# A change to a kernel

A Trainium2 kernel in Tile. Each change is traced through the code before it is run; then its result is given, and at the end why.

## The inputs

From the reference program:

~~~python
kernel_name = 'mk_gnn_resnorm_d2_gnn_r8_e5a633'
~~~

The reference program's inputs, by name, type and shape:

~~~text
x: float32 [6250, 256]
src: int32 [100000]
dst: int32 [100000]
L0_gnn_weight: float32 [512, 256]
L0_gnn_bias: float32 [256]
L1_gnn_W_gc: float32 [256, 256]
L1_gnn_b_gc: float32 [256]
L1_gnn_W_res: float32 [256, 256]
L1_gnn_b_res: float32 [256]
L1_gnn_Wg: float32 [256, 64]
L1_gnn_bg: float32 [64]
L1_gnn_w1: float32 [64, 256, 512]
L1_gnn_b1: float32 [64, 512]
L1_gnn_w2: float32 [64, 512, 256]
L1_gnn_b2: float32 [64, 256]
L1_gnn_gamma: float32 [256]
L1_gnn_beta: float32 [256]
~~~

## The kernel

This version passes the check below. Parts that the changes do not touch are left out, as marked.

~~~python
from contextlib import ExitStack
import concourse.bass as bass
import concourse.tile as tile
from concourse import mybir
from concourse.bass import ds
from concourse.masks import make_identity
from concourse._compat import with_exitstack
F32 = mybir.dt.float32
F16 = mybir.dt.float16
BF16 = mybir.dt.bfloat16
I32 = mybir.dt.int32
AF = mybir.ActivationFunctionType
OP = mybir.AluOpType
AX = mybir.AxisListType
PSUM = bass.MemoryType.PSUM
DRAM = bass.MemoryType.DRAM
P = 128
N = 6250
D = 256
E = 100000
H = 512
NEXP = 64
CAP = 1024
EPS = 1e-5
NT = (N + P - 1) // P
NCH = (E + P - 1) // P
ETAIL = E - (NCH - 1) * P
NPAD = NT * P
ACH, DCH = 200, 264
DENSE, EDGE, MORE = 448, 384, 368
ND = (EDGE + MORE + P - 1) // P
DWIN = 10
DMAXG = 8
NACC = NPAD + P
WROWS = 2 * P
NWIDE = NEXP + (2 * N - NEXP * (P + 1)) // WROWS
BPE = CAP // P
NBLK = NEXP * BPE
WSTATIC = 28
NSTATIC = 44
RB = 7
OHB = 4
RBUF = (4, 6)
SECOND = {"x1": 2, "pT": 1, "t2": 2, "pB": 1, "pC": 1}
DX = D + NEXP
LAYER = {"xw": 3, "xb": 3, "po": 2, "o": 5, "rv": 2, "h3": 2}
FIRST = 64
OUTSIDE = float(1 << 20)
def rows(t):
    return min(P, N - t * P)
def edge_groups(c0, c1, width, most):
    groups = []
    while c0 < c1:
# ... lines 54 to 63 left out
AGRP = edge_groups(0, ACH, DWIN, DMAXG)
DGRP = AGRP + edge_groups(ACH, DCH, DWIN, DMAXG)
FINE = 24
GGRP = edge_groups(DCH, NCH - FINE, P, 16) + edge_groups(NCH - FINE, NCH, P, 4)
AT_ONCE = max(i for i, (_, g) in enumerate(GGRP) if g >= 7)
# ... lines 69 to 81 left out
TLAST, GNEED = tile_groups()
NG = NCH - DCH
class Steps:
    def __init__(self):
        self.now, self.queue, self.n = 0, [], 0
    def after(self, steps, fn):
        self.n += 1
        self.queue.append((self.now + steps, self.n, fn))
    def advance(self):
        self.now += 1
        while True:
            due = sorted((q for q in self.queue if q[0] <= self.now), key=lambda q: q[:2])
            if not due:
                return
            self.queue.remove(due[0])
            due[0][2]()
    def drain(self):
        while self.queue:
            self.advance()
class Track:
    def __init__(self, items, begin, end):
        self.items, self.n, self.done, self.begin, self.end = iter(items), len(items), 0, begin, end
    def at(self, step):
        due = self.n if step >= self.end else self.n * max(0, step + 1 - self.begin) // (self.end - self.begin)
        while self.done < due:
            next(self.items)()
            self.done += 1
# ... lines 109 to 131 left out
):
    nc = tc.nc
    def inclusive_sums(pool, start, n, tag):
        cur, step = start, 1
        while step < n:
            nxt = pool.tile([P, n], F32, name=f"{tag}_{step}")
            nc.vector.tensor_copy(nxt[:, :step], cur[:, :step])
            nc.vector.tensor_add(nxt[:, step:], cur[:, step:], cur[:, : n - step])
            cur, step = nxt, 2 * step
        return cur
    def ceil_div_p(pool, res, v, shape, tag):
        i = pool.tile(shape, I32, name=f"{tag}_i")
        nc.vector.tensor_scalar(i, v, float(P - 1), None, op0=OP.add)
        nc.vector.tensor_single_scalar(i, i, 7, op=OP.arith_shift_right)
        nc.vector.tensor_copy(res, i)
    dram = ctx.enter_context(tc.tile_pool(name="dram", bufs=1, space=DRAM))
    const = ctx.enter_context(tc.tile_pool(name="const", bufs=1))
    x3_rows = dram.tile([NPAD, 3, D], BF16, name="x3_rows")
    xw_rows = dram.tile([NPAD, D], F32, name="xw_rows")
    h3_rows = dram.tile([NPAD, 2, 3, P], BF16, name="h3_rows")
    x1_rows = dram.tile([NPAD, D], F32, name="x1_rows")
    xx_tok = dram.tile([NPAD, D], F32, name="xx_tok")
    core = dram.tile([2 * NPAD, D], F32, name="core")
    ident = const.tile([P, P], F32, name="ident")
    make_identity(nc, ident)
    iota_p = const.tile([P, 1], F32, name="iota_p")
    nc.gpsimd.iota(iota_p, pattern=[[0, 1]], base=0, channel_multiplier=1,
                   allow_small_or_imprecise_dtypes=True)
    iota_row = const.tile([P, P], F32, name="iota_row")
    nc.gpsimd.iota(iota_row, pattern=[[1, P]], base=0, channel_multiplier=0,
                   allow_small_or_imprecise_dtypes=True)
    eps_col = const.tile([P, 1], F32, name="eps_col")
    nc.vector.memset(eps_col, EPS)
    ones = const.tile([P, P], F32, name="ones")
    nc.vector.memset(ones, 1.0)
    gpctx = ExitStack()
    gp = gpctx.enter_context(tc.tile_pool(name="gp", bufs=1, side="right"))
    acc = gp.tile([P, 2, NACC], F32, name="acc")
    deg = gp.tile([P, NT], F32, name="deg")
    hist = gp.tile([P, NT], F32, name="hist")
    rsq_in = gp.tile([P, NT], F32, name="rsq_in")
    keep = gpctx.enter_context(tc.tile_pool(name="keep", bufs=1, side="right"))
    sound = keep.tile([P, 1], F32, name="sound")
    doubt = keep.tile([P, 1], F32, name="doubt")
    with ExitStack() as gctx:
        ep = gctx.enter_context(tc.tile_pool(name="ep", bufs=1))
        src_i = ep.tile([P, NCH], I32, name="src_i")
        nc.sync.dma_start(src_i, src_t)
        adj_pool = gctx.enter_context(tc.tile_pool(name="adj_pool", bufs=1))
        adj_a = adj_pool.tile([P, NT, DENSE], BF16, name="adj_a")
        adj_b = adj_pool.tile([P, NT, MORE], BF16, name="adj_b")
        ep1ctx = ExitStack()
        ep1 = ep1ctx.enter_context(tc.tile_pool(name="ep1", bufs=1))
        iota_h = ep1.tile([P, DWIN * NT], F16, name="iota_h")
        iota_bf = ep.tile([P, P], BF16, name="iota_bf")
        iota_lo = ep.tile([P, P, OHB], BF16, name="iota_lo")
        iota_hi = ep1.tile([P, NT, OHB], BF16, name="iota_hi")
# ... lines 189 to 196 left out
        ones_bf = ep.tile([P, 1], BF16, name="ones_bf")
        nc.vector.memset(ones_bf, 1.0)
        bias0_b = ep1.tile([P, D], F32, name="bias0_b")
        nc.scalar.dma_start(bias0_b, bass.AP(tensor=L0_gnn_bias.tensor, offset=L0_gnn_bias.offset,
                                             ap=[[0, P], [1, D]]))
        w0 = ep1.tile([P, 4, D], F32, name="w0")
        nc.scalar.dma_start(w0, L0_gnn_weight.rearrange("(k p) n -> p k n", p=P))
        rel = ep.tile([P, NCH], F32, name="rel")
        ngp = (NG + OHB - 1) // OHB * OHB
        near = ep.tile([P, ngp], BF16, name="near")
        nlh = (NCH + OHB - 1) // OHB * OHB
        lo = ep1.tile([P, nlh], BF16, name="lo")
        hi = ep1.tile([P, nlh], BF16, name="hi")
        ng = len(DGRP) + len(GGRP)
        base_i = ep.tile([1, ng], I32, name="base_i")
        wlo = ep1.tile([P, ng], F32, name="wlo")
        whi = ep1.tile([P, ng], F32, name="whi")
        extra = ep.tile([1, 2], I32, name="extra")
        nothing = ep1.tile([P, 512], F32, name="nothing")
# ... lines 216 to 224 left out
        with tc.tile_pool(name="pl", bufs=1) as pl, tc.tile_pool(name="pps", bufs=1, space=PSUM) as pps:
            dst_i = pl.tile([P, NCH], I32, name="dst_i")
            nc.sync.dma_start(dst_i, dst_t)
            dst_f = pl.tile([P, NCH], F32, name="dst_f")
            need = pl.tile([P, len(GGRP)], F32, name="need")
# ... lines 230 to 236 left out
            upmost = pl.tile([P, P], F32, name="upmost")
            nc.vector.tensor_scalar(upmost, ones, iota_p, None, op0=OP.is_gt)
            nc.vector.tensor_copy(dst_f, dst_i)
            pfirst = pps.tile([P, 2, 512], F32, name="pfirst")
# ... lines 241 to 244 left out
            first = pl.tile([P, NCH], F32, name="first")
            nc.vector.tensor_copy(first.rearrange("p (k c) -> p k c", k=2), pfirst[:, :, :half])
            base = pl.tile([P, NCH], F32, name="base")
            late = pl.tile([P, DCH], F32, name="late")
# ... lines 249 to 255 left out
            gbase = pl.tile([P, ng], F32, name="gbase")
            of_gathered = [r for r in runs if r[0] >= len(DGRP)]
            of_counted = [r for r in runs if r[0] < len(DGRP)]
            def bases(some):
                for i, c0, col, g, n in some:
                    gv = first[:, c0 : c0 + n * g].rearrange("p (n g) -> p n g", g=g)
                    nc.vector.tensor_copy(base[:, col : col + n * g].rearrange("p (n g) -> p n g", g=g),
                                          gv[:, :, 0:1].to_broadcast([P, n, g]))
            def group_bases(some):
                for i, c0, col, g, n in some:
                    nc.vector.tensor_copy(gbase[:, i : i + n],
                                          base[:, col : col + n * g].rearrange("p (n g) -> p g n", g=g)[:, 0, :])
# ... lines 268 to 270 left out
            wdst = pl.tile([P, ng], I32, name="wdst")
            wtmp = pl.tile([P, ng], I32, name="wtmp")
# ... lines 273 to 283 left out
            bad = pl.tile([P, 4], F32, name="bad")
            least = pl.tile([P, len(DGRP)], F32, name="least")
# ... lines 286 to 295 left out
            out_w = pl.tile([P, NCH], F32, name="out_w")
# ... lines 297 to 299 left out
            real = pl.tile([P, 1], F32, name="real")
# ... lines 301 to 306 left out
            hi_i = pl.tile([P, NCH], I32, name="hi_i")
# ... lines 308 to 311 left out
            lo_i = pl.tile([P, NCH], I32, name="lo_i")
# ... lines 313 to 322 left out
        def gather_rows(r, table, index):
            nc.gpsimd.indirect_dma_start(out=r, out_offset=None, in_=table,
                                         in_offset=bass.IndirectOffsetOnAxis(ap=index, axis=0))
        def group_sums(steps, sums, pt, j, turned=None, lag=(3, 5)):
            def turn():
                for h in range(2):
                    nc.tensor.transpose(pt[:, h, :], sums[:, h * P : (h + 1) * P], ident)
                if turned is not None:
                    turned()
            def add():
                b = nc.vector.value_load(base_i[0:1, j : j + 1], min_val=0, max_val=N - 1)
                a = acc[:, :, ds(b, P)]
                nc.vector.tensor_add(a, a, pt)
            steps.after(lag[0], turn)
            steps.after(lag[1], add)
        def near4(pool, c0):
            oh = pool.tile([P, P, OHB], BF16, name="oh4")
            nc.vector.tensor_tensor(oh, iota_lo, near[:, None, c0 : c0 + OHB].to_broadcast([P, P, OHB]), op=OP.is_equal)
            return oh
        def dense_product(steps, psd, parts, side, windows):
            pd = {(h, w): psd.tile([P, b - a], F32, name=f"pd{h}{w}") for h in range(2) for w, (_, a, b, _) in enumerate(windows)}
            nxt = []
            def one(t, half):
                while half == 0 and len(nxt) < 3 and t + len(nxt) < NT:
                    nxt.append(parts(t + len(nxt)))
                x3 = nxt[0]
                for k in range(3 * half, 3 * half + 3):
                    s, h = divmod(k, 2)
                    for w, (adj, a, b, _) in enumerate(windows):
                        nc.tensor.matmul(pd[h, w], side(x3, s, h), adj[:, t, a:b], start=(t == 0 and s == 0),
                                         stop=(t == NT - 1 and s == 2))
                if half:
                    nxt.pop(0)
            def add():
                for (h, w), v in pd.items():
                    _, a, b, to = windows[w]
                    to = acc[:, h, to : to + b - a]
                    nc.vector.tensor_add(to, to, v)
            return [lambda t=t, k=k: one(t, k) for t in range(NT) for k in range(2)] + [lambda: steps.after(1, add)]
        def clear_sums():
            with tc.For_i(0, trips[1], 1) as t:
                one = ones[:, None, :].to_broadcast([P, 2, P])
                nc.vector.tensor_sub(acc[:, :, ds(t * P, P)], one, one)
        def any_order(table, counts):
            with ExitStack() as c:
                wk = c.enter_context(tc.tile_pool(name="wkx", bufs=2))
                ps = c.enter_context(tc.tile_pool(name="psx", bufs=2, space=PSUM))
                with tc.For_i(0, trips[0], 1) as ch:
                    si = wk.tile([P, 1], I32, name="si")
                    nc.vector.tensor_copy(si, src_i[:, ds(ch, 1)])
                    di = wk.tile([P, 1], I32, name="di")
                    nc.sync.dma_start(di, dst_t[:, ds(ch, 1)])
                    to = wk.tile([P, 1], F32, name="to")
                    nc.vector.tensor_copy(to, di)
                    if counts:
                        r = wk.tile([P, D], F32, name="r")
                        gather_rows(r, table, si[:, 0:1])
                    else:
                        r3 = wk.tile([P, 2, 3, P], BF16, name="r3")
                        gather_rows(r3.rearrange("p h s c -> p (h s c)"), table.rearrange("n h s c -> n (h s c)"),
                                    si[:, 0:1])
                        r = wk.tile([P, D], F32, name="r")
# ... lines 385 to 388 left out
                    for w0_ in range(0, NPAD, P):
                        tw = wk.tile([P, 1], F32, name="tw")
                        nc.vector.tensor_scalar(tw, to, float(-w0_), None, op0=OP.add)
                        oh = wk.tile([P, P], F32, name="ohx")
                        nc.vector.tensor_scalar(oh, iota_row, tw, None, op0=OP.is_equal)
                        px = ps.tile([P, 2, P], F32, name="px")
# ... lines 395 to 398 left out
                        if counts:
                            pc = ps.tile([P, NT], F32, name="pc")
# ... lines 401 to 406 left out
        def held(free, name):
            while not free[name]:
                yield 1
            free[name] -= 1
        def layer1(wk, ps, row, agg, rdeg, rsq_out, free, used=None, ready=None, begin=None):
            yield from held(free, "xw")
            xw = wk.tile([P, D], F32, name="xw", bufs=LAYER["xw"])
# ... lines 414 to 416 left out
            xb = wk.tile([P, D], F32, name="xb", bufs=LAYER["xb"])
# ... lines 418 to 424 left out
            po = ps.tile([P, D], F32, name="po1", bufs=LAYER["po"])
# ... lines 426 to 431 left out
            o = wk.tile([P, D], F32, name="o", bufs=LAYER["o"])
# ... lines 433 to 437 left out
            sm = wk.tile([P, 2], F32, name="sm", bufs=6)
            ss, sd = sm[:, 0:1], sm[:, 1:2]
            junk = wk.tile([P, D], F32, name="junk", bufs=2)
# ... lines 441 to 446 left out
            bn = wk.tile([P, 6], F32, name="bn", bufs=4)
            nc.vector.bn_stats(bn, o)
            mv = wk.tile([P, 2], F32, name="mv", bufs=4)
# ... lines 450 to 459 left out
            h3 = wk.tile([P, 2, 3, P], BF16, name="h3", bufs=LAYER["h3"])
# ... lines 461 to 465 left out
            rv = wk.tile([P, 2, P], F32, name="rv", bufs=LAYER["rv"])
            nc.vector.scalar_tensor_tensor(rv, ov, rsq_out, part[0], op0=OP.mult, op1=OP.subtract)
            free["o"] += 1
            yield 1
            nc.scalar.copy(part[1], rv)
            yield 1
            nc.vector.tensor_sub(part[2], rv, part[1])
# ... lines 473 to 476 left out
        def staged(steps, gen):
            def go():
                wait = next(gen, None)
                if wait is not None:
                    steps.after(wait, go)
            go()
        with ExitStack() as c:
            wk = c.enter_context(tc.tile_pool(name="wkg", bufs=2))
            ps1 = c.enter_context(tc.tile_pool(name="ps1", bufs=1, space=PSUM))
            ps2 = c.enter_context(tc.tile_pool(name="ps2", bufs=2, space=PSUM))
# ... lines 487 to 491 left out
            rsq_out = wk.tile([P, NT], F32, name="rsq_out", bufs=1)
            rdegs = wk.tile([P, NT], F32, name="rdegs", bufs=1)
# ... lines 494 to 497 left out
            def edge_rows(pool, ch, dt):
                oh = pool.tile([P, P], dt, name="oh")
                r = rel[:, ch : ch + 1]
                if dt == F32 and ch % 2 and ch - DCH > 12:
                    nc.vector.tensor_scalar(oh, iota_row, r, None, op0=OP.is_equal)
                else:
                    nc.scalar.activation(oh, iota_row, AF.Abs, bias=r, scale=-1.0)
                    nc.scalar.activation(oh, oh, AF.Relu, bias=ones[:, 0:1], scale=-1.0)
                return oh
            def group_end(g_, po):
                j = len(DGRP) + g_
                lag = (1, 1, 3, 5, 5, 6) if g_ < AT_ONCE else (0,) * 6
                sums = wk.tile([P, D + 1], F32, name="sums")
                pt = ps1.tile([P, 3, P], F32, name="pt")
                def turned():
                    ohw = wk.tile([P, P], F32, name="ohw", bufs=2)
                    nc.vector.tensor_scalar(ohw, iota_row, wlo[:, j : j + 1], None, op0=OP.is_equal)
                    ohn = wk.tile([P, NT], F32, name="ohn", bufs=2)
                    nc.vector.tensor_scalar(ohn, iota_row[:, :NT], whi[:, j : j + 1], sums[:, D:],
                                            op0=OP.is_equal, op1=OP.mult)
                    def count():
                        nc.tensor.matmul(pt[:, 2, :NT], ohw, ohn, start=True, stop=True)
                    if lag[0]:
                        steps.after(lag[0], count)
                    else:
                        count()
                steps.after(lag[1], lambda: nc.scalar.copy(sums, po))
                group_sums(steps, sums, pt[:, :2, :], j, turned, lag[2:4])
                steps.after(lag[4], lambda: nc.vector.tensor_add(deg, deg, pt[:, 2, :NT]))
                steps.after(lag[5], lambda: complete.__setitem__(0, g_))
            def gathered():
                ahead = 4
                ready = []
                def more_rows(ch):
                    if ch >= NCH:
                        return
                    i = ch - DCH
                    if ch < xch:
                        ready.append(edge_rows(ohf, ch, F32))
                    else:
                        if i % OHB == 0 or near_now[0] is None:
                            near_now[0] = near4(ohp, i - i % OHB)
                        ready.append(near_now[0][:, :, i % OHB])
                near_now = [None]
                with tc.tile_pool(name="stf", bufs=1, side="right") as stf, \
                        tc.tile_pool(name="ohf", bufs=6, side="right") as ohf:
                    bufs_f = [stf.tile([P, D + 1], F32, name=f"rows{i}") for i in range(7)]
# ... lines 545 to 548 left out
                    for g_, (c0, g) in enumerate(GGRP[:xgrp]):
                        po = ps2.tile([P, D + 1], F32, name="po")
# ... lines 551 to 561 left out
                for g_, (c0, g) in enumerate(GGRP):
                    if g_ < xgrp:
                        continue
                    po = ps2.tile([P, D + 1], F32, name="po")
# ... lines 566 to 577 left out
            def three(wx, t0):
                n = min(2, NT - t0)
                nodes = slice(t0 * P, (t0 + n) * P)
                xt = wx.tile([P, 2, D], F32, name="xt")
                x3 = wx.tile([P, 2, 3, D], BF16, name="x3")
                v = xt[:, :n, :]
                nc.sync.dma_start(v, x[nodes, :].rearrange("(t p) c -> p t c", p=P))
                yield 4
                nc.scalar.copy(x3[:, :n, 0, :], v)
                yield 1
                nc.vector.tensor_sub(v, v, x3[:, :n, 0, :])
                yield 1
                nc.scalar.copy(x3[:, :n, 1, :], v)
                yield 1
                nc.vector.tensor_sub(x3[:, :n, 2, :], v, x3[:, :n, 1, :])
                yield 1
                nc.sync.dma_start(x3_rows[nodes].rearrange("(t p) s c -> p t s c", p=P), x3[:, :n])
            def own(wx, psx, t):
                row = slice(t * P, (t + 1) * P)
                tt = wx.tile([P, 2, P], F32, name="tt")
                nc.sync.dma_start(tt, xtv[:, :, row])
                yield 4
                po = psx.tile([P, D], F32, name="px")
# ... lines 601 to 603 left out
                xw = wx.tile([P, D], F32, name="xwo")
                nc.scalar.copy(xw, po)
                yield 2
                nc.sync.dma_start(xw_rows[row, :], xw)
            def low_rows(ohc, c0):
                ohl = ohc.tile([P, P, OHB], BF16, name="ohl")
                nc.vector.tensor_tensor(ohl, iota_lo, lo[:, None, c0 : c0 + OHB].to_broadcast([P, P, OHB]),
                                        op=OP.is_equal)
                return ohl
            def high_rows(pool, c0):
                ohh = pool.tile([P, NT, OHB], BF16, name="ohh")
                nc.vector.tensor_tensor(ohh, iota_hi, hi[:, None, c0 : c0 + OHB].to_broadcast([P, NT, OHB]),
                                        op=OP.is_equal)
                return ohh
            ph, n_by_source = [None], [0]
            def by_source(low, high):
                nc.tensor.matmul(ph[0], low, high, start=(n_by_source[0] == 0), stop=(n_by_source[0] == NCH - 1))
                n_by_source[0] += 1
            def counts(ohc, psa):
# ... lines 623 to 626 left out
                lows, places, pa = {}, {}, [None]
                def prepare(ch):
                    if ch >= DCH:
                        return
                    if ch % OHB == 0:
                        lows[ch] = low_rows(ohc, ch), high_rows(ohc, ch)
                    oha = ohc.tile([P, NT * DWIN], BF16, name="oha", bufs=4)
                    nc.vector.tensor_scalar(oha, iota_h, rel[:, ch : ch + 1], None, op0=OP.is_equal)
                    places[ch] = oha
                def add(j, pa):
                    adj, most = (adj_a, DENSE - DWIN) if j < len(AGRP) else (adj_b, MORE - DWIN)
                    b = nc.vector.value_load(base_i[0:1, j : j + 1], min_val=0, max_val=most)
                    a = adj[:, :, ds(b, 1)]
                    nc.vector.tensor_add(a, a, pa[:, :, 0:1])
                    b = nc.scalar.value_load(base_i[0:1, j : j + 1], min_val=0, max_val=most)
                    nc.scalar.copy(adj[:, :, ds(b + 1, DWIN - 1)], pa[:, :, 1:])
                def one(ch):
                    for k in range(0, 3) if ch == 0 else (2,):
                        prepare(ch + k)
                    j, first, last = where[ch]
                    if first:
                        pa[0] = psa[0].tile([P, NT, DWIN], F32, name="pa")
                    low, high = (v[:, :, ch % OHB] for v in lows[ch - ch % OHB])
                    nc.tensor.matmul(pa[0].rearrange("p t w -> p (t w)"), low, places.pop(ch), start=first, stop=last)
                    by_source(low, high)
                    if last:
                        steps.after(2, lambda pa=pa[0]: add(j, pa))
                return [lambda ch=ch: one(ch) for ch in range(DCH)]
            def sources():
                made = {}
                def prepare(c0):
                    if c0 < NCH:
                        ohh = high_rows(ohp, c0)
                        ohs = ohp.tile([P, P, OHB], BF16, name="ohs")
                        nc.vector.tensor_tensor(ohs, iota_lo, lo[:, None, c0 : c0 + OHB].to_broadcast([P, P, OHB]),
                                                op=OP.is_equal)
                        made[c0] = ohs, ohh
                def one(c0):
                    for k in (0, 1) if c0 == DCH else (1,):
                        prepare(c0 + k * OHB)
                    ohs, ohh = made.pop(c0)
                    for k in range(min(OHB, NCH - c0)):
                        by_source(ohs[:, :, k], ohh[:, :, k])
                return [lambda c0=c0: one(c0) for c0 in range(DCH, NCH, OHB)]
            def by_destination(psg):
                pieces = [(adj_a, d, min(P, DENSE - d), d // P) for d in range(0, DENSE, P)]
                pieces += [(adj_b, d - EDGE, min(P, EDGE + MORE - d), d // P) for d in range(EDGE, EDGE + MORE, P)]
                pg = psg.tile([P, len(pieces)], F32, name="pg")
                def some(w, t0, t1):
                    adj, a, n, _ = pieces[w]
                    for t in range(t0, t1):
                        nc.tensor.matmul(pg[:n, w : w + 1], adj[:, t, a : a + n], ones_bf,
                                         start=(t == 0), stop=(t == NT - 1))
                def add():
                    for w, (_, _, n, t) in enumerate(pieces):
                        a = deg[:n, t : t + 1]
                        nc.vector.tensor_add(a, a, pg[:n, w : w + 1])
                return [lambda w=w, t0=t0: some(w, t0, min(t0 + 7, NT)) for w in range(len(pieces))
                        for t0 in range(0, NT, 7)] + [lambda: steps.after(2, add)]
            def out_degrees(ph, psf):
                nc.vector.tensor_copy(hist, ph)
                over = wk.tile([P, 2], F32, name="over", bufs=1)
# ... lines 689 to 691 left out
                pf = psf.tile([P, 1], F32, name="pf")
# ... lines 693 to 700 left out
            def first_layer(t, wl, psl):
# ... lines 702 to 705 left out
                def begin():
                    passed[0] += 1
                    nc.vector.tensor_scalar_max(rdeg, deg[:, t : t + 1], 1.0)
                    nc.vector.reciprocal(rdeg, rdeg)
                staged(steps, layer1(wl, psl, row, lambda k: acc[:, k, row], rdeg, rsq_out[:, t : t + 1], free,
                                     lambda: nc.scalar.copy(acc[:, :, row],
                                                            nothing[:, : 2 * P].rearrange("p (h c) -> p h c", h=2)),
                                     lambda: TLAST[t] <= complete[0] and passed[0] == turn, begin))
            passed = [0, 0]
            X_END, A_END, END = 44, 262, 320
            DA_END, DB_END, B_GAP = 386, 476, 3.8
            with tc.manual_schedule(engines=ordered), ExitStack() as c1:
                cx, ca, cb, hold, cd, cg = (ExitStack() for _ in range(6))
                wx3 = cx.enter_context(tc.tile_pool(name="wx3", bufs=7))
# ... lines 720 to 728 left out
                def dense(end, adj, n, to):
                    psd = cd.enter_context(tc.tile_pool(name="psd", bufs=1, space=PSUM, side="right"))
                    xd = cd.enter_context(tc.tile_pool(name="xd", bufs=4, side="right"))
                    def parts(t):
                        x3 = xd.tile([P, 3, D], BF16, name="x3d")
                        nc.sync.dma_start(x3, x3_rows[t * P : (t + 1) * P])
                        return x3
                    return Track(dense_product(steps, psd, parts, lambda x3, s, h: x3[:, s, h * P : (h + 1) * P],
                                               [(adj, 0, n, to)]), steps.now + 1, end)
                def work(i):
                    nonlocal due, wl, psl, ohp, dense_done
                    if i == X_END + 9:
                        cx.close()
                        st = c1.enter_context(tc.tile_pool(name="st", bufs=1))
                        for k in range(nbuf):
                            bufs.append(st.tile([P, 3 * D + 1], BF16, name=f"rows3{k}"))
                            nc.vector.memset(bufs[k][:, 3 * D :], 1.0)
                        ohp = c1.enter_context(tc.tile_pool(name="ohp", bufs=3))
                        psh = hold.enter_context(tc.tile_pool(name="psh", bufs=1, space=PSUM))
                        ph[0] = psh.tile([P, NT], F32, name="ph")
                        ohc = hold.enter_context(tc.tile_pool(name="ohc", bufs=3))
                        psx = ca.enter_context(tc.tile_pool(name="psx1", bufs=1, space=PSUM))
                        psa[0] = ca.enter_context(tc.tile_pool(name="psa", bufs=3, space=PSUM))
                        wx = ca.enter_context(tc.tile_pool(name="wx", bufs=3))
# ... lines 753 to 758 left out
                    if i == A_END:
                        ca.close()
                        psa[0] = cb.enter_context(tc.tile_pool(name="psb", bufs=2, space=PSUM))
                        tracks.append(dense(DA_END, adj_a, DENSE, 0))
                    if i == END:
                        cb.close()
                        with tc.tile_pool(name="psf", bufs=1, space=PSUM) as psf:
                            out_degrees(ph[0], psf)
                        hold.close()
                        wl = c1.enter_context(tc.tile_pool(name="wl", bufs=2))
                        psl = c1.enter_context(tc.tile_pool(name="psl", bufs=1, space=PSUM))
                        psg = cg.enter_context(tc.tile_pool(name="psg", bufs=1, space=PSUM))
# ... lines 771 to 790 left out
                while True:
                    work(i)
                    if i == END + 40:
                        for k, n in enumerate((NCH, NT)):
                            trips.append(nc.values_load(extra[0:1, k : k + 1], min_val=0, max_val=n))
                    if i < NG - 1:
                        next(rows_of_g)
# ... lines 798 to 809 left out
        with ExitStack() as c:
            wk = c.enter_context(tc.tile_pool(name="wkr", bufs=1))
            ps = c.enter_context(tc.tile_pool(name="psr", bufs=1, space=PSUM))
            with tc.For_i(0, trips[1], 1) as t:
                agg = wk.tile([P, 2, P], F32, name="agg")
                nc.vector.tensor_copy(agg, acc[:, :, ds(t * P, P)])
                a = acc[:, :, ds(t * P, P)]
                nc.vector.tensor_sub(a, agg, agg)
                rdeg = wk.tile([P, 2], F32, name="rdeg")
                nc.vector.tensor_copy(rdeg[:, 0:1], deg[:, ds(t, 1)])
                nc.vector.tensor_copy(rdeg[:, 1:2], hist[:, ds(t, 1)])
                nc.vector.tensor_scalar_max(rdeg, rdeg, 1.0)
                nc.scalar.activation(rdeg[:, 1:2], rdeg[:, 1:2], AF.Sqrt)
                nc.vector.reciprocal(rdeg, rdeg)
                for _ in layer1(wk, ps, ds(t * P, P), lambda k: agg[:, k, :], rdeg[:, 0:1], rdeg[:, 1:2], dict(LAYER)):
                    pass
        ep1ctx.close()
        rt = gctx.enter_context(tc.tile_pool(name="rt", bufs=1))
        keep2 = gpctx.enter_context(tc.tile_pool(name="keep2", bufs=1, side="right"))
        top = keep2.tile([P, 2, NT], F32, name="top")
        sofar = keep2.tile([P, NEXP], BF16, name="sofar")
        nc.vector.memset(sofar, 0.0)
        table = keep2.tile([P, 2, NBLK], F32, name="table")
        zero = rt.tile([P, D], F32, name="zero")
        nc.vector.memset(zero, 0.0)
        wg = rt.tile([P, 2, NEXP], F32, name="wg")
        nc.scalar.dma_start(wg, L1_gnn_Wg.rearrange("(k p) n -> p k n", p=P))
        wide = []
        for n, w in (("wres", L1_gnn_W_res), ("wgc", L1_gnn_W_gc)):
            wt = rt.tile([P, 2, DX], F32, name=n)
# ... lines 840 to 842 left out
        bcol = rt.tile([P, 2, 2], F32, name="bcol")
        for i, v in enumerate((L1_gnn_b_gc, L1_gnn_b_res)):
            nc.scalar.dma_start(bcol[:, i, :], v.rearrange("(k p) -> p k", p=P))
        bias3 = rt.tile([3, DX], BF16, name="bias3")
        def widen(wk, ps):
            for w in wide:
                for k in range(2):
                    pn = ps.tile([P, 2, P], F32, name="pT")
# ... lines 851 to 853 left out
                    wt = wk.tile([P, 2, P], F32, name="t2", bufs=SECOND["t2"])
                    nc.scalar.copy(wt, pn)
                    yield 1
                    pc = ps.tile([P, NEXP], F32, name="pC")
                    for h in range(2):
                        nc.tensor.matmul(pc, wt[:, h, :], wg[:, h, :], start=(h == 0), stop=(h == 1))
                    yield 1
                    nc.scalar.copy(w[:, k, D:], pc)
            nc.vector.tensor_add(bcol[:, 0, :], bcol[:, 0, :], bcol[:, 1, :])
            brow = [wk.tile([P, DX], F32, name="xl")[:1, :] for _ in range(2)]
# ... lines 864 to 868 left out
            pc = ps.tile([P, NEXP], F32, name="pC")
# ... lines 870 to 875 left out
            parts = wk.tile([P, 2, NBLK], BF16, name="blk", bufs=3).rearrange("p s n -> p (s n)")[:1, :]
# ... lines 877 to 883 left out
        enum = rt.tile([P, NEXP], F32, name="enum")
        nc.vector.tensor_scalar(enum, iota_row[:, :NEXP], float(-NEXP), None, op0=OP.add)
        upper = rt.tile([P, P], BF16, name="upper")
        nc.vector.tensor_scalar(upper, iota_row, iota_p, None, op0=OP.is_gt)
        full_bf = rt.tile([P, P], BF16, name="full_bf")
        nc.vector.memset(full_bf, 1.0)
        iota_b = rt.tile([P, NBLK], F16, name="iota_b")
        nc.gpsimd.iota(iota_b, pattern=[[1, NBLK]], base=1, channel_multiplier=0,
                       allow_small_or_imprecise_dtypes=True)
        tile_no = rt.tile([P, NT], F32, name="tile_no")
        nc.gpsimd.iota(tile_no, pattern=[[1, NT]], base=0, channel_multiplier=0,
                       allow_small_or_imprecise_dtypes=True)
        live = rt.tile([P, NT], F32, name="live")
        nc.vector.memset(live, 1.0)
        nc.vector.tensor_scalar(live[:, NT - 1 :], iota_p, float(rows(NT - 1)), None, op0=OP.is_lt)
        twice = rt.tile([P, 2], F32, name="twice")
        for s in range(2):
            nc.vector.tensor_scalar(twice[:, s : s + 1], iota_p, 2.0, float(s + 1), op0=OP.mult, op1=OP.add)
        def mixed(*lists):
            lists = [list(v) for v in lists]
            while any(lists):
                for v in lists:
                    if v:
                        v.pop(0)()
        def layer2(wk, ps, pq, row, agg, rsq, top_t, last, number, free, waiting, to_table, ready=None):
            vec = nc.vector
            yield from held(free, "x1")
            x1 = wk.tile([P, D], F32, name="x1", bufs=SECOND["x1"])
# ... lines 912 to 914 left out
            pn = ps.tile([P, 2, P], F32, name="pT")
# ... lines 916 to 920 left out
            t2 = wk.tile([P, 2, P], F32, name="t2", bufs=SECOND["t2"])
# ... lines 922 to 925 left out
            pr = pq.tile([P, DX], F32, name="pR")
# ... lines 927 to 931 left out
            pg = pq.tile([P, DX], F32, name="pG")
# ... lines 933 to 936 left out
            xl = wk.tile([P, DX], F32, name="xl")
# ... lines 938 to 940 left out
            sel = wk.tile([P, 2, NEXP], BF16, name="sel", bufs=3)
            at = wk.tile([P, 2], F32, name="at", bufs=3)
            tmp = wk.tile([P, NEXP], F32, name="tmp")
            both = wk.tile([P, NEXP], BF16, name="both")
            place = wk.tile([P, 2], F32, name="place", bufs=3)
# ... lines 946 to 959 left out
            if last is not None:
                first.append(lambda: vec.tensor_scalar(place, place, last, None, op0=OP.mult))
            mixed(first, *([waiting.pop(0)] if waiting else []))
            free["pB"] += 1
            nc.sync.dma_start(xx_tok[row, :], xl[:, :D])
            yield 5
            yield from held(free, "pC")
            pc = ps.tile([P, NEXP], F32, name="pC")
# ... lines 968 to 970 left out
            rank = wk.tile([P, 2, NEXP], F32, name="rank")
            slot = wk.tile([P, 2], F32, name="slot")
            pi = wk.tile([P, 2], I32, name="pi")
            ij = wk.tile([P, 2, 2], I32, name="ij")
            fj = wk.tile([P, 2, 2], F32, name="fj")
            blk = wk.tile([P, 2, NBLK], BF16, name="blk", bufs=3)
            rw = wk.tile([P, 2, P], BF16, name="rw", bufs=3)
# ... lines 978 to 999 left out
            rs = wk.tile([P, 2, 2, P], BF16, name="rs", bufs=3)
# ... lines 1001 to 1005 left out
        with ExitStack() as c:
            st = c.enter_context(tc.tile_pool(name="st2", bufs=1))
            ohg = c.enter_context(tc.tile_pool(name="ohg2", bufs=4))
            wk = c.enter_context(tc.tile_pool(name="wkg2", bufs=2))
            ps1 = c.enter_context(tc.tile_pool(name="ps3", bufs=1, space=PSUM))
            both_po = ps1.tile([P, 2, 2, P], F32, name="both_po")
            nbuf, ng2 = 12, NCH - DCH
            bufs = [st.tile([P, 2, 3, P], BF16, name=f"rows3{i}") for i in range(nbuf)]
# ... lines 1014 to 1016 left out
            def gathered3():
                ready = [near4(ohg, 0), near4(ohg, OHB)]
                for g_, (c0, g) in enumerate(GGRP):
                    po = both_po[:, g_ % 2, :, :]
                    for ch in range(c0, c0 + g):
# ... lines 1022 to 1032 left out
                        if ch == c0 + g - 1:
                            sums = wk.tile([P, D], F32, name="sums")
                            lag = (1, 3, 5, 6) if g_ < AT_ONCE else (0, 0, 0, 0)
                            steps.after(lag[0], lambda po=po, sums=sums: nc.scalar.copy(sums, po.rearrange("p h c -> p (h c)")))
                            pt = ps1.tile([P, 2, P], F32, name="pt")
# ... lines 1038 to 1040 left out
            def parts3(t):
                x3 = wk.tile([P, 2, 3, P], BF16, name="x3", bufs=5)
                nc.sync.dma_start(x3, h3_rows[t * P : (t + 1) * P])
                return x3
            D2_END = 116
            T_GAP = (ng2 - D2_END - 12) / NT
            with tc.manual_schedule(engines=ordered), ExitStack() as c2:
                cd = ExitStack()
                psd = cd.enter_context(tc.tile_pool(name="psd2", bufs=1, space=PSUM))
# ... lines 1050 to 1053 left out
                def to_table(pairs):
                    for rw, blk in pairs:
                        for i in range(2):
                            nc.tensor.matmul(pw[i], rw[:, i, :], blk, start=not made, stop=(len(made) == 2 * NT - 1))
                        made.append(rw)
                rows_of_g = gathered3()
                i, t, due = 0, 0, 0.0
                while i < ng2 or len(made) < 2 * NT or steps.queue:
# ... lines 1062 to 1064 left out
                    if i == D2_END + 3:
                        cd.close()
                        psq = c2.enter_context(tc.tile_pool(name="psq", bufs=1, space=PSUM))
                        psw = c2.enter_context(tc.tile_pool(name="psw", bufs=1, space=PSUM))
                        pw += [psw.tile([P, NBLK], F32, name=f"pw{k}") for k in range(2)]
# ... lines 1070 to 1092 left out
        with ExitStack() as c:
            wk = c.enter_context(tc.tile_pool(name="wkr2", bufs=1))
            ps = c.enter_context(tc.tile_pool(name="psr2", bufs=1, space=PSUM))
            with tc.For_i(0, trips[1], 1) as t:
                agg = wk.tile([P, 2, P], F32, name="agg")
                nc.vector.tensor_copy(agg, acc[:, :, ds(t * P, P)])
                col = wk.tile([P, 4], F32, name="col")
                for k, v in enumerate((rsq_in, live, tile_no)):
                    nc.vector.tensor_copy(col[:, k : k + 1], v[:, ds(t, 1)])
                best = wk.tile([P, 2], F32, name="best")
                def add_table(pairs):
                    pw = [ps.tile([P, NBLK], F32, name=f"pw{i}") for i in range(2)]
                    for s, (rw, blk) in enumerate(pairs):
                        for i in range(2):
                            nc.tensor.matmul(pw[i], rw[:, i, :], blk, start=(s == 0), stop=(s == 1))
                    for i in range(2):
                        nc.vector.tensor_add(table[:, i, :], table[:, i, :], pw[i])
# ... lines 1110 to 1114 left out
    route = ctx.enter_context(tc.tile_pool(name="route", bufs=1))
    gate1 = route.tile([P, NT], F32, name="gate1")
    gate2 = route.tile([P, NT], F32, name="gate2")
    take = route.tile([P, NBLK + 2], I32, name="take")
    give = route.tile([P, NBLK + 2], I32, name="give")
    unit_exp = route.tile([1, 2, P], I32, name="unit_exp")
    unit_blk = route.tile([1, 2, P], I32, name="unit_blk")
    b1c = route.tile([P, 2, 4, P], F32, name="b1c")
    more = route.tile([1, 2], I32, name="more")
    with ExitStack() as c:
        rp = c.enter_context(tc.tile_pool(name="rp", bufs=1))
        wk = c.enter_context(tc.tile_pool(name="wkr", bufs=3))
        ps = c.enter_context(tc.tile_pool(name="psr", bufs=1, space=PSUM))
        b1s = rp.tile([NEXP, H], F32, name="b1s")
        nc.sync.dma_start(b1s, L1_gnn_b1)
        ex = rp.tile([P, NT], F32, name="ex")
# ... lines 1131 to 1135 left out
        every = rp.tile([P, P], BF16, name="every")
        nc.vector.memset(every, 1.0)
        ptot = ps.tile([P, NEXP], F32, name="ptot")
        nc.tensor.matmul(ptot, every, sofar, start=True, stop=True)
        kept = rp.tile([P, NEXP], F32, name="kept")
        nc.vector.tensor_scalar_min(kept, ptot, float(CAP))
        nblk = rp.tile([P, NEXP], F32, name="nblk")
        ceil_div_p(rp, nblk, kept, [P, NEXP], "nblk")
        units = rp.tile([P, 2, NEXP], F32, name="units")
        half = rp.tile([P, NEXP], I32, name="half")
# ... lines 1146 to 1150 left out
        place = rp.tile([P, 2, NEXP], F32, name="place")
# ... lines 1152 to 1160 left out
        which = rp.tile([P, NBLK], F32, name="which")
# ... lines 1162 to 1167 left out
        none = rp.tile([P, NBLK], F32, name="none")
# ... lines 1169 to 1171 left out
        for k in range(2):
            le = wk.tile([P, NEXP], F32, name="le")
            nc.vector.tensor_scalar(le, upto[k], iota_p, None, op0=OP.is_le)
            eb = wk.tile([P, 1], F32, name="eb")
            nc.vector.tensor_reduce(eb, le, AX.X, OP.add)
            beyond = wk.tile([P, 1], F32, name="beyond")
            nc.vector.tensor_scalar(beyond, eb, float(NEXP), None, op0=OP.is_ge)
            nc.vector.tensor_scalar_min(eb, eb, float(NEXP - 1))
            pe = ps.tile([P, 3, P], F32, name="pe")
# ... lines 1181 to 1183 left out
            ub = wk.tile([P, NEXP], F32, name="ub")
            nc.vector.tensor_mul(ub, le, place[:, k, :])
            fb = wk.tile([P, 1], F32, name="fb")
# ... lines 1187 to 1194 left out
            ebt = wk.tile([NEXP, P], F32, name="ebt")
            nc.vector.tensor_copy(ebt, pe[:NEXP, 1, :])
            pb1 = ps.tile([P, 4, P], F32, name="pb")
# ... lines 1198 to 1201 left out
    xx_pool = ctx.enter_context(tc.tile_pool(name="xx_pool", bufs=1))
    xx_all = xx_pool.tile([P, NT, D], F32, name="xx_all")
    x1_all = xx_pool.tile([P, NT, D], F32, name="x1_all")
    beta_b = xx_pool.tile([P, D], F32, name="beta_b")
    gamma_b = xx_pool.tile([P, D], F32, name="gamma_b")
# ... lines 1207 to 1213 left out
    def fetch(wp, e):
        w1t = wp.tile([P, 2 * H], F32, name="w1t")
        nc.sync.dma_start(w1t, w1v[ds(e, 1)].rearrange("o p f -> (o p) f"))
        w2t = wp.tile([P, 4 * D], F32, name="w2t")
        nc.sync.dma_start(w2t, w2v[ds(e, 1)].rearrange("o p f -> (o p) f"))
        b2b = wp.tile([P, D], F32, name="b2b")
        nc.sync.dma_start(b2b, L1_gnn_b2[ds(e, 1), :].to_broadcast([P, D]))
        return w1t, w2t, b2b
    def rows_of(k, wk, b):
        nh = 2 - k
        ix = wk.tile([P, 2, nh], I32, name=f"ix{k}", bufs=RBUF[k])
        nc.gpsimd.tensor_copy(ix[:, 0, :], take[:, ds(b, nh)])
        nc.gpsimd.tensor_copy(ix[:, 1, :], give[:, ds(b, nh)])
        xb = wk.tile([P, nh, D], F32, name=f"xb{k}", bufs=RBUF[k])
        for h in range(nh):
            nc.gpsimd.indirect_dma_start(out=xb[:, h, :], out_offset=None, in_=xx_tok,
                                         in_offset=bass.IndirectOffsetOnAxis(ap=ix[:, 0, h : h + 1], axis=0))
        return ix, xb
    def unit(k, wk, ps, w1t, w2t, b2b, ix, xb, bias):
        nh = 2 - k
        pt = ps.tile([P, 2, 2, P], F32, name="pt")
# ... lines 1235 to 1238 left out
        xt = wk.tile([P, 2, nh, P], F32, name=f"xt{k}")
        nc.vector.tensor_copy(xt, pt[:, :, :nh, :])
        ph = ps.tile([P, 4, 2, P], F32, name="ph")
        h1 = wk.tile([P, 4, nh, P], F32, name=f"h1{k}")
# ... lines 1243 to 1248 left out
        else:
# ... lines 1250 to 1253 left out
            hr = wk.tile([P, H], F32, name="hr")
# ... lines 1255 to 1263 left out
        ob = wk.tile([P, nh, D], F32, name=f"ob{k}")
        for h in range(nh):
            po = ps.tile([P, D], F32, name="po")
# ... lines 1267 to 1275 left out
    with ExitStack() as c:
        wp = c.enter_context(tc.tile_pool(name="wp", bufs=4))
        gk = c.enter_context(tc.tile_pool(name="gkm", bufs=1))
        wk = c.enter_context(tc.tile_pool(name="wkm", bufs=3))
        ps = c.enter_context(tc.tile_pool(name="psm", bufs=2, space=PSUM))
# ... lines 1281 to 1308 left out
        for k, done in enumerate((WSTATIC, NSTATIC)):
            gives.clear()
            with tc.For_i(0, n_more[k], 1) as i:
                e = nc.sync.value_load(unit_exp[0:1, k, ds(i + done, 1)], min_val=0, max_val=NEXP - 1)
                b = nc.gpsimd.value_load(unit_blk[0:1, k, ds(i + done, 1)], min_val=0, max_val=NBLK)
                bu = wk.tile([P, 4], F32, name="bu")
                nc.vector.tensor_copy(bu, b1c[:, k, :, ds(i + done, 1)].rearrange("p c o -> p (c o)"))
                unit(k, wk, ps, *fetch(wp, e), *rows_of(k, gk, b), lambda hc: bu[:, hc : hc + 1])
    with ExitStack() as c:
        fp = c.enter_context(tc.tile_pool(name="fp", bufs=1))
        wk = c.enter_context(tc.tile_pool(name="wkf", bufs=6))
        ones_bf = fp.tile([P, P], BF16, name="ones_bf")
        nc.vector.memset(ones_bf, 1.0)
        picks = fp.tile([P, 3], F32, name="picks")
        for i in range(3):
            nc.vector.tensor_scalar(picks[:, i : i + 1], iota_p, float(i), None, op0=OP.is_equal)
        def three_rows(v, name):
            rest = fp.tile([P, D], F32, name=f"{name}_rest")
            part = fp.tile([P, 3, D], BF16, name=f"{name}_part")
            res = fp.tile([P, D], BF16, name=name)
            nc.vector.tensor_copy(part[:, 0, :], v)
            nc.vector.tensor_sub(rest, v, part[:, 0, :])
            nc.vector.tensor_copy(part[:, 1, :], rest)
            nc.vector.tensor_sub(part[:, 2, :], rest, part[:, 1, :])
            nc.vector.tensor_scalar(res, part[:, 0, :], picks[:, 0:1], None, op0=OP.mult)
            for i in (1, 2):
                nc.vector.scalar_tensor_tensor(res, part[:, i, :], picks[:, i : i + 1], res, op0=OP.mult, op1=OP.add)
            return res
        gain = fp.tile([P, D], F32, name="gain")
        mean = fp.tile([P, D], F32, name="mean")
        shift = fp.tile([P, D], F32, name="shift")
        ordered = {mybir.EngineType.PE, mybir.EngineType.DVE, mybir.EngineType.Activation, mybir.EngineType.SP}
        with tc.manual_schedule(engines=ordered):
            with tc.tile_pool(name="pacc", bufs=1, space=PSUM) as pacc, tc.tile_pool(name="pd", bufs=3, space=PSUM) as pd:
                centre = fp.tile([P, D], F32, name="centre")
                total = pacc.tile([P, D], F32, name="total")
                spread = pacc.tile([P, D], F32, name="spread")
                squares = []
                def add_squares():
                    t, n, sq = squares.pop(0)
                    nc.tensor.matmul(spread, ones[:n], sq[:n], start=(t == 0), stop=(t == NT - 1))
                for t in range(NT):
                    n = rows(t)
                    ys = wk.tile([P, 2, D], F32, name="ys")
# ... lines 1353 to 1357 left out
                    if t == 0:
                        pc = pd.tile([P, D], F32, name="d")
# ... lines 1360 to 1362 left out
                    sq = wk.tile([P, D], F32, name="sq")
                    if t % 2:
                        d = pd.tile([P, D], F32, name="d")
# ... lines 1366 to 1378 left out
                off = fp.tile([P, D], F32, name="off")
# ... lines 1380 to 1386 left out
            with tc.tile_pool(name="pz", bufs=8, space=PSUM) as pz:
                pairs = [(t, min(t + 2, NT)) for t in range(0, NT, 2)]
                zs, mvs = {}, {}
                def span(p):
                    a, b = pairs[p]
                    return rows(b - 1), b - a, slice(a, b)
                def residual(p):
                    n, w, ts = span(p)
                    zs[p] = pz.tile([P, 2, D], F32, name="z")
                    nc.tensor.matmul(zs[p][:n, :w, :], ident[:n, :n], x1_all[:n, ts, :], start=True, stop=False)
                def scaled(p):
                    n, w, ts = span(p)
                    nc.vector.tensor_mul(xx_all[:n, ts, :], xx_all[:n, ts, :],
                                         gain[:n, None, :].to_broadcast([n, w, D]))
                    nc.tensor.matmul(zs[p][:n, :w, :], ident[:n, :n], xx_all[:n, ts, :], start=False, stop=False)
                def shifted(p):
                    n, w, ts = span(p)
                    nc.tensor.matmul(zs[p][:n, :w, :], ones_bf[:, :n], shift3[:, None, :].to_broadcast([P, w, D]),
                                     start=False, stop=True)
                def statistics(p):
                    n, w, ts = span(p)
                    mvs[p] = wk.tile([P, 2, 2], F32, name="mv")
                    for i in range(w):
                        bn = wk.tile([P, 6], F32, name="bn")
                        nc.vector.bn_stats(bn[:n], zs[p][:n, i, :])
                        nc.vector.bn_aggr(mvs[p][:n, i, :], bn[:n])
                def root(p):
                    n, w, ts = span(p)
                    sd = wk.tile([P, 2, 2], F32, name="sd")
                    nc.scalar.activation(sd[:n, 0, :w], mvs[p][:n, :w, 1], AF.Sqrt, bias=eps_col[:n])
                    return sd
                def finish(p, sd):
                    n, w, ts = span(p)
                    nc.vector.reciprocal(sd[:n, 0, :w], sd[:n, 0, :w])
                    nc.vector.scalar_tensor_tensor(sd[:n, 1, :w], mvs[p][:n, :w, 0], -1.0, sd[:n, 0, :w],
                                                   op0=OP.mult, op1=OP.mult)
                    o = wk.tile([P, 2, D], F32, name="o")
                    for i in range(w):
                        nc.scalar.activation(o[:n, i, :], zs[p][:n, i, :], AF.Identity, bias=sd[:n, 1, i : i + 1],
                                             scale=sd[:n, 0, i : i + 1])
                    a = pairs[p][0] * P
                    nc.sync.dma_start(out[a : a + (w - 1) * P + n, :].rearrange("(t p) d -> p t d", p=n), o[:n, :w, :])
# ... lines 1429 to 1448 left out
_INS = ["L0_gnn_weight", "L0_gnn_bias", "L1_gnn_W_gc", "L1_gnn_b_gc", "L1_gnn_W_res", "L1_gnn_b_res", "L1_gnn_Wg",
        "L1_gnn_bg", "L1_gnn_w1", "L1_gnn_b1", "L1_gnn_w2", "L1_gnn_b2", "L1_gnn_gamma", "L1_gnn_beta"]
_OUTS = [((N, D), "float32")]
def kernel(**inputs):
# ... lines 1453 to 1465 left out
    for name, v in laid:
        a = _np.ascontiguousarray(v)
        arrays[f"in_{name}_dram"] = a
        args.append(nc.dram_tensor(f"in_{name}_dram", a.shape, _mybir.dt.from_np(a.dtype), kind="ExternalInput").ap())
    for i, (shape, dtype) in enumerate(_OUTS):
        dt = _mybir.dt.from_np(_np.dtype(dtype))
        args.append(nc.dram_tensor(f"out_{i}_dram", shape, dt, kind="ExternalOutput").ap())
# ... lines 1473 to 1478 left out
~~~

## The check

Each version is built for the chip and then run in the instruction-level simulator with its race detector on. The run must end, and the outputs must be finite and agree with the reference within bounds. A version can fail by a data race, a semaphore race, a deadlock, NaN or inf, wrong values, a read of memory that it has not written, or a refusal by the build. The simulator fills memory that was never written with NaN and refuses most reads of bytes that still belong to an earlier tile. Tile gives a tile its slot at its first write; tiles of one tag take their slots in the order in which the code first writes them, while other ready work may be reordered; a deadlock over slots is found when the kernel is built.

## Change 1, to the kernel above

~~~diff
--- before.py
+++ after.py
@@ -624,7 +624,7 @@
                 for j, (c0, g) in enumerate(DGRP):
                     for ch in range(c0, c0 + g):
                         where[ch] = (j, ch == c0, ch == c0 + g - 1)
-                lows, places, pa = {}, {}, [None]
+                lows, places, pa, firsts = {}, {}, [None], []
                 def prepare(ch):
                     if ch >= DCH:
                         return
@@ -635,11 +635,13 @@
                     places[ch] = oha
                 def add(j, pa):
                     adj, most = (adj_a, DENSE - DWIN) if j < len(AGRP) else (adj_b, MORE - DWIN)
+                    b = nc.scalar.value_load(base_i[0:1, j : j + 1], min_val=0, max_val=most)
+                    others = nc.scalar.copy(adj[:, :, ds(b + 1, DWIN - 1)], pa[:, :, 1:])
+                    for v in firsts:
+                        tc.declare_no_dep(others.ins, v.ins, reason="a first column lies in front of all columns stored later")
                     b = nc.vector.value_load(base_i[0:1, j : j + 1], min_val=0, max_val=most)
                     a = adj[:, :, ds(b, 1)]
-                    nc.vector.tensor_add(a, a, pa[:, :, 0:1])
-                    b = nc.scalar.value_load(base_i[0:1, j : j + 1], min_val=0, max_val=most)
-                    nc.scalar.copy(adj[:, :, ds(b + 1, DWIN - 1)], pa[:, :, 1:])
+                    firsts.append(nc.vector.tensor_add(a, a, pa[:, :, 0:1]))
                 def one(ch):
                     for k in range(0, 3) if ch == 0 else (2,):
                         prepare(ch + k)
~~~

### Trace

1. The hunks, in order.
 - `lows, places, pa, firsts = {}, {}, [None], []` adds a Python list, one per call of `counts`.
 - `add` now traces the ScalarE load of `base_i` and the ScalarE copy of columns b+1 to b+9 first. It then declares no dependency between that copy and every earlier first-column add in `firsts`, and last traces the VectorE load and the add on column b. Touched: `adj_a`, `adj_b`, `base_i`, and the PSUM tile `pa` (tag `pa`, bufs 3 in `psa`, 2 in `psb`). No shape or index changes.

2. Names and operands. `others` is the return of `nc.scalar.copy`, and `firsts` holds returns of `nc.vector.tensor_add`; both are used through `.ins`. `declare_no_dep` is called on `tc` with two instructions and a reason. No printed line of the passing code calls it, so its signature cannot be confirmed from the page. `b` is reassigned between the two uses, but each `ds` is built straight after its own load, so the copy uses the ScalarE value and the add the VectorE value.

3. Is the new trace order correct inside one group? The copy writes columns b+1..b+9; the add reads and writes column b. They are disjoint, so swapping them leaves the values unchanged. Both read `pa`: `[P, 50, 10]` F32 is 2000 bytes, one bank. The Trainium skill's PSUM page says a ScalarE read and a VectorE read of one bank and quadrant at once collide. The same tensor is still read by both in trace order, and Tile serializes same-bank pairs of two engines within a tensor. The declared pair is (this copy, earlier adds), and `firsts` does not yet hold this group's add, so the order copy(j) then add(j) over `pa` stays.

4. What did the dropped edges protect? Both sides have register offsets, so the tracker must take copy(j) as possibly overlapping add(j') for j' < j. Real overlap needs b(j') in [b(j)+1, b(j)+9]. Groups come from `inclusive`-style window bases: base is the first destination of a group, and the gathered edges are in destination order if sorted. For sorted edges, b(j') <= b(j), so add(j') at column b(j') lies at or before b(j), in front of b(j)+1. First trip: j=0, `firsts` empty. Second: j=1, copy writes b1+1.., add(0) touched b0 <= b1. Disjoint. Middle and last trips in `adj_a` are alike.

5. Is the order of the bases ensured? `base_i` is made in omitted lines, and `any_order` with `sound`/`doubt` exists for unsound input; `min_val=0, max_val=most` bounds the load. Where the bases go through a clamp to [0, most], a clamped sequence stays nondecreasing. At the change from `adj_a` to `adj_b` the bases are relative to another start, but those are different tiles; a declared pair across them had no edge to lose.

6. Other relations that remain. The add(j) against copy(j') for j' < j is a true one: b(j) may lie in b(j')+1..b(j')+9, and then add(j) must read what copy(j') stored. This is never declared away: only `others` against earlier adds is. copy(j) over copy(j') is on one engine. Within ScalarE the later copy overwrites columns b(j)+1.., possibly already written by copy(j') with partial counts: is data lost?

7. That overlap: the first column is added because a destination may be shared by two adjacent groups; columns beyond b(j) have no earlier edges when sorted, so the stored values there are zeros, and overwriting is right. Copies on ScalarE run in strict FIFO order, as in the passing order.

8. Does dropping an edge uncover a transitive one? Consider copy(j) against add(j-1) previously ordered: the wait on VectorE also stood for earlier things. The chain add(j-1) → copy(j-1) → add(j) → copy(j) becomes copy(j-1) → copy(j) on ScalarE by overlap, and copy(j) → add(j) by overlap and `pa`. add(j) after add(j-1) on VectorE in order. Slot release of `pa` depends on all its accessors, including the add, so a matmul reusing the slot waits for both engines.

9. Does the race detector see physical overlap or symbolic overlap? If it uses executed addresses, copy(j) and add(j-1) touch distinct bf16 columns. The page does not say which it uses; the columns are apart in every byte for ordered bases, so the accesses themselves do not conflict.

10. Could a later reader miss a write? `dense_product` and `by_destination` read `adj_a` and `adj_b` on TensorE. The last traced writer in each group is add(j), which is ordered after copy(j) through `pa` and `adj`; VectorE is FIFO and Tile attaches completion waits. A reader that waits for add(j) therefore has copy(j) and all earlier adds behind it. The initial clear of `adj_a` and `adj_b` stands in omitted lines; the declared pairs do not name it, so its edge to the first copy stays.

11. Deadlock? `manual_schedule` keeps the printed order on each engine it lists. ScalarE waits for the last matmul of the group, VectorE waits for ScalarE's copy, and the copy no longer waits for earlier adds. All new edges point from earlier to later traced instructions, so no cycle appears. With 2 slots in `psb`, group j+2 waits for add(j), which was traced two steps after its last matmul, as before.

12. Weighing. The riskiest access is the copy to `ds(b + 1, DWIN - 1)` running beside an earlier add on `ds(b, 1)`. It is closed by the offset `b + 1` together with nondecreasing bases; the making of the bases is left out, but the store (not add) of nine columns only makes sense for such bases. What remains is the builder's treatment of `declare_no_dep`. The forecast is that the version passes.

Verdict before the run: it passes the check (chance of passing: 82 in 100).

### Result

The version passed the check. It also gave the right result on a Trainium2 chip.

## Why change 1 passed

A near version failed with a data race:

~~~text
PsumBankConflict: PSUM bank conflict (core 0): Activation READ(pa_1081) and the earlier DVE READ(pa_1081) both use PSUM bank 5, partitions 0-31, and nothing orders them: the earlier instruction is DVE instruction #256 and engine Activation is only synchronized with DVE instructions through #246.
Prior Instruction I-1192 : DVE TensorTensor wait:S[PE_49]>=88 out=[dt.bfloat16@adj_a_99_set:R[DVE_tmp_41090][[21952, 128], [448, 49]]] in=[dt.bfloat16@adj_a_99_set:R[DVE_tmp_41090][[21952, 128], [448, 49]], dt.float32@pa_1081_set:[[490, 128], [10, 49]]] op=AluOpType.add 
[cut]
~~~

From that version to this one:

~~~diff
--- before.py
+++ after.py
@@ -636,11 +636,11 @@
                 def add(j, pa):
                     adj, most = (adj_a, DENSE - DWIN) if j < len(AGRP) else (adj_b, MORE - DWIN)
-                    b = nc.vector.value_load(base_i[0:1, j : j + 1], min_val=0, max_val=most)
-                    a = adj[:, :, ds(b, 1)]
-                    firsts.append(nc.vector.tensor_add(a, a, pa[:, :, 0:1]))
                     b = nc.scalar.value_load(base_i[0:1, j : j + 1], min_val=0, max_val=most)
                     others = nc.scalar.copy(adj[:, :, ds(b + 1, DWIN - 1)], pa[:, :, 1:])
                     for v in firsts:
                         tc.declare_no_dep(others.ins, v.ins, reason="a first column lies in front of all columns stored later")
+                    b = nc.vector.value_load(base_i[0:1, j : j + 1], min_val=0, max_val=most)
+                    a = adj[:, :, ds(b, 1)]
+                    firsts.append(nc.vector.tensor_add(a, a, pa[:, :, 0:1]))
                 def one(ch):
                     for k in range(0, 3) if ch == 0 else (2,):
~~~

The easiest break is the shared read of `pa`. The ScalarE copy reads `pa[:, :, 1:]` and the VectorE add reads `pa[:, :, 0:1]`: different columns of one 1960-byte tile in one bank. The PSUM skill page counts read against read in one bank and quadrant as a collision.

In this version the loop `for v in firsts` runs before this group's add is appended, so `declare_no_dep` never names the two reads of one `pa`. The add is traced after the copy and keeps its dependency on it.

The near version appended the add first, so the loop also freed the copy from the add of its own group. Its message is that pair: Activation READ(pa_1081) against DVE READ(pa_1081), bank 5, with DVE #256 unordered because Activation was synchronized only through #246. The unchanged kernel traced the same add before the same copy without `declare_no_dep` and passed, so the call is what removed the `pa` ordering too.

For earlier groups the freed pair reads different `pa` tiles. Where a slot is reused, its next matmul waits for the old tile's release, and the copy waits for that matmul. In `adj`, an earlier add lies at a column no later than b(j), while the copy starts at `b + 1`; this needs nondecreasing bases, whose making is only partly printed. Later readers are covered because each add still follows its copy.

The trace in hindsight. The forecast was right. Step 3 decided it: "`firsts` does not yet hold this group's add, so the order copy(j) then add(j) over `pa` stays". The near version's message confirms that point.

Step 3 has one false number: "`[P, 50, 10]` F32 is 2000 bytes". NT is (6250 + 127) // 128 = 49, so the tile is `[P, 49, 10]`, 1960 bytes, as the printed strides 490 and 10 by 49 show. It still fits one bank. Step 4 also misnames a source: the groups come from `edge_groups`, not from "`inclusive`-style window bases", and the printed `bases` copies each group's base from `first`.

Steps 4, 5 and 7 rested on left-out lines for the order of the bases; the pass supports them for the tested input only. The doubt in step 2 about `declare_no_dep` is settled: the build accepts the call.

To carry over. When a change declares two instructions independent because their columns in one tensor are disjoint, check every other operand they share: two engines reading one PSUM bank and quadrant still need an order. Check also whether the list of exempted instructions already holds the current group's own one.
